# A change to a kernel

A Trainium2 kernel in raw Bass. Each change is traced through the code before it is run; then its result is given, and at the end why.

## The inputs

The reference program's inputs, by name, type and shape:

~~~text
x: float32 [256, 512]
src: int32 [4352]
dst: int32 [4352]
edge_weight: float32 [4352]
L0_gnn_W: float32 [512, 512]
L0_gnn_b: float32 [512]
L0_mix_W_qkv: float32 [512, 1536]
L0_mix_random_matrix: float32 [64, 32]
L0_mix_W_out: float32 [512, 512]
L0_mix_b_out: float32 [512]
L0_ffn_Wg: float32 [512, 8]
L0_ffn_bg: float32 [8]
L0_ffn_W1: float32 [8, 512, 64]
L0_ffn_b1: float32 [8, 64]
L0_ffn_W2: float32 [8, 64, 512]
L0_ffn_b2: float32 [8, 512]
L1_gnn_weight: float32 [512, 512]
L1_gnn_bias: float32 [512]
L1_mix_w_qkv: float32 [1536, 512]
L1_mix_b_qkv: float32 [1536]
L1_mix_w_proj: float32 [512, 512]
L1_mix_b_proj: float32 [512]
L1_mix_w_feat: float32 [256, 512]
L1_ffn_ln1_g: float32 [512]
L1_ffn_ln1_b: float32 [512]
L1_ffn_Wr: float32 [512, 64]
L1_ffn_codebook: float32 [64, 64]
L1_ffn_W1: float32 [64, 512, 64]
L1_ffn_b1: float32 [64, 64]
L1_ffn_W2: float32 [64, 64, 512]
L1_ffn_b2: float32 [64, 512]
L1_ffn_Ws1: float32 [512, 1024]
L1_ffn_bs1: float32 [1024]
L1_ffn_Ws2: float32 [1024, 512]
L1_ffn_bs2: float32 [512]
L1_ffn_ffln_g: float32 [512]
L1_ffn_ffln_b: float32 [512]
L1_ffn_Wf1: float32 [512, 64]
L1_ffn_bf1: float32 [64]
L1_ffn_Wf2: float32 [64, 512]
L1_ffn_bf2: float32 [512]
~~~

## The kernel

This version passes the check below. Parts that the changes do not touch are left out, as marked.

~~~python
from contextlib import ExitStack
import numpy as np
import concourse.bass as bass
from concourse import mybir
ALU = mybir.AluOpType
ACT = mybir.ActivationFunctionType
F32 = mybir.dt.float32
F32R = mybir.dt.float32r
F16 = mybir.dt.float16
I32 = mybir.dt.int32
U32 = mybir.dt.uint32
P = 128
T = 256
D = 512
NT = T // P
KT = D // P
# ... lines 17 to 21 left out
E0 = 8
E1 = 64
DFF = 64
# ... lines 25 to 41 left out
SLOTS = 4
RAWS = 4
UNSPLIT = 2
V0, GNN0, OUT0, UP0, DOWN0, GNN1, K1, Q1, V1, PROJ1, FFN1 = range(11)
# ... lines 46 to 56 left out
BODY = 4
LAPS = (len(FFN1_ORDER) - STEADY) // BODY
assert SLOTS == BODY and RAWS == BODY
def at(n, lap, step):
    return n if lap is None else lap * step + n
def raw_index(i):
# ... lines 63 to 69 stand in the diff
SMALL = HD + KT * E0
ST_FEAT, ST_RF = 0, KT * M1
# ... lines 72 to 81 stand in the diff
    "bn": LN, "mv": LN, "var": LN, "rstd": LN, "xn": NORMS,
    "turned": NORMS, "hi": CUTS, "lo": CUTS,
# ... lines 84 to 90 stand in the diff
    stage, _, what = name.rpartition("_")
    before = 0
    for other, times in SERIES.get(what, ()):
        if other == stage:
            return f"all_{what}", before
        before += times
    return name, 0
def nth(name, n):
    return series(name)[1] + n
# ... lines 100 to 105 left out
def gnn_kernel(nc, x, edges, stream, cols, small, bg, rows0, rows1, codebook, b2_0, b2_1, wf2, out):
    with ExitStack() as ctx:
# ... lines 108 to 110 left out
        def sem(name):
            name = series(name)[0]
            if name not in sems:
                sems[name] = ctx.enter_context(nc.semaphore(name))
            return sems[name]
        bank = [ctx.enter_context(nc.psum_tensor(f"bank{i}", [P, 512], F32)) for i in range(8)]
        raw = sb("raw", [P, RAWS, 2048])
        w_hi = [sb(f"w_hi{i}", [P, 2048], F32R) for i in range(SLOTS)]
        w_lo = [sb(f"w_lo{i}", [P, 2048], F32R) for i in range(SLOTS)]
# ... lines 120 to 123 left out
        xn = sb("xn", [P, NT, D])
        xT_hi = sb("xT_hi", [P, 1024], F32R)
        xT_lo = sb("xT_lo", [P, 1024], F32R)
# ... lines 127 to 130 left out
        wide_hi = sb("wide_hi", [P, 2048], F32R)
        wide_lo = sb("wide_lo", [P, 2048], F32R)
# ... lines 133 to 137 left out
        fb = sb("fb", [P, 1024])
        adj_hi = sb("adj_hi", [P, 2, 512], F32R)
        adj_lo = sb("adj_lo", [P, 2, 512], F32R)
        sel = sb("sel", [P, (GROUPS - SHARED_GROUPS) * P], F16)
        rows = sb("rows", [P, 3, D])
        colsb = sb("colsb", [P, COLS])
        smr = sb("small_raw", [P, SMALL])
        b2s = sb("b2s", [E1 + 1, D])
        wf2s = sb("wf2s", [P, D])
        cbs = sb("cbs", [64, E1])
        bgs = sb("bgs", [P, E0])
        ident = sb("ident", [P, P])
# ... lines 150 to 155 left out
        ones = sb("ones", [P, P], F32R)
# ... lines 157 to 168 left out
        lg = sb("logits", [P, NT, E1])
# ... lines 170 to 172 left out
        topf = sb("topf", [P, NT, 8])
        wk = sb("wk", [P, NT, 8])
        comb = sb("comb", [P, NT, P])
        comb2 = xn[:, 1, 0:NT * P].rearrange("p (n e) -> p n e", n=NT)
        combT = blockmask
        combT16 = iota[:, 0:T // 2].bitcast(F16)
        rT = xn[0:64, 0, 0:T]
        iota2 = smr[:, 0:64].bitcast(F16)
# ... lines 181 to 195 left out
        def tile_of(t, tt):
            return t[:, 0:KT * T].rearrange("p (k t) -> p k t", k=KT)[:, :, tt * P:(tt + 1) * P]
        def tile_of_bank(b):
            return bank[b][:, :].rearrange("p (k t) -> p k t", k=KT)
        def values(t, tt, at=0, to=D // 2):
# ... lines 201 to 207 left out
        def _(sp):
            sp.dma_start(edge_i[:, 2, :], edges[:, 2, :]).then_inc(sem("ew_in"), 16)
            for tt in range(NT):
                sp.dma_start(xs[:, tt, :], x[tt * P:(tt + 1) * P, :]).then_inc(sem(f"x{tt}_in"), 16)
            def load(r, lap=None):
                if r >= RAWS + UNSPLIT:
                    sp.wait_ge(sem("raw_used"), at(r - RAWS - UNSPLIT + 1, lap, BODY))
                elif r >= RAWS:
                    sp.wait_ge(sem("fold_done"), nth("fold_done", 2 * (r - RAWS) + 2))
                sp.dma_start(raw[:, r % RAWS, :], stream[at(r, lap, BODY)]).then_inc(sem(f"raw_in{r % RAWS}"), 16)
            sp.dma_start(smr[:, :], small).then_inc(sem("small_in"), 16)
            load(0)
# ... lines 220 to 226 stand in the diff
            sp.dma_start(cbs[:, :], codebook).then_inc(sem("codebook_in"), 16)
            sp.dma_start(rows[:, 0:2, :], rows1[0:2, :].partition_broadcast(P)).then_inc(sem("rows1_in"), 16)
            steady = N_RAW - LAPS * BODY
            for r in range(3, steady):
                load(r)
                if r == 10:
                    sp.wait_ge(sem("o_done"), nth("o_done", 2))
                    sp.dma_start(rows[:, ROW_V1, :], rows1[ROW_V1, :].partition_broadcast(P))\
                      .then_inc(sem("v1_row_in"), 16)
                if r == 14:
                    sp.wait_ge(sem("ffn0_out"), 2)
                    sp.dma_start(b2s[0:E1, :], b2_1).then_inc(sem("b2_1_in"), 16)
                    sp.wait_ge(sem("wf2_zero"), 1)
                    sp.dma_start(wf2s[64:P, :], wf2).then_inc(sem("wf2_in"), 16)
                    sp.dma_start(wf2s[0:1, :], rows1[4:5, :]).then_inc(sem("wf2_in"), 16)
# ... lines 242 to 244 left out
            sp.wait_ge(sem("y_done"), 2)
            sp.dma_start(out[0:P, :], xs[:, 0, :]).then_inc(sem("stored"), 16)
            for h in range(2):
                a = slice(h * 256, (h + 1) * 256)
                sp.wait_ge(sem("y_done"), 3 + h)
                sp.dma_start(out[P:2 * P, a], xs[:, 1, a]).then_inc(sem("stored"), 16)
            sp.wait_ge(sem("stored"), 16 * 3)
        @block.gpsimd
        def _(pool):
            pool.memset(mhalf[:, :], -0.5).then_inc(sem("mhalf_made"), 1)
            pool.memset(ident[:, :], 0.0).then_inc(sem("zeroed"), 1)
# ... lines 256 to 272 left out
            def base1():
                pool.wait_ge(sem("rows1_in"), 16)
                for n, row in enumerate((ROW_GNN1, ROW_PROJ1)):
                    for tt in range(NT):
# ... lines 277 to 280 left out
                        pool.tensor_tensor(base[:, tt, :], (base if n else xs)[:, tt, :], rows[:, row, :],
                                           ALU.add).then_inc(sem("base1"), 1)
# ... lines 283 to 295 left out
            pool.memset(fb[0:64, 0:T], 1.0).then_inc(sem("f2_ones"), 1)
            rsqrt("ln5")
        def weights_ready(eng, i, lap=None):
            eng.wait_ge(sem("raw_used"), at(raw_index(i) - UNSPLIT + 1, lap, BODY))
        @block.tensor
        def _(pe):
# ... lines 302 to 305 left out
            def early(o, parts, late, first=True):
                for k, (a_hi, a_lo, b_hi, b_lo) in enumerate(parts):
                    pe.matmul(o, a_hi, b_hi, start=(first and k == 0), stop=False)
                    if late == "a":
                        pe.matmul(o, a_hi, b_lo, start=False, stop=False)
                    else:
                        pe.matmul(o, a_lo, b_hi, start=False, stop=False)
            def after_low(o, parts, late, event, n):
                pe.wait_ge(sem(event), nth(event, n))
                for k, (a_hi, a_lo, b_hi, b_lo) in enumerate(parts):
                    x, y = (a_lo, b_hi) if late == "a" else (a_hi, b_lo)
                    ins = pe.matmul(o, x, y, start=False, stop=(k == len(parts) - 1))
                return ins
            def grouped(o, parts, late, event, n, first=True):
                early(o, parts, late, first)
                return after_low(o, parts, late, event, n)
            def token_parts(t_hi, t_lo, i, tt):
                return [(t_hi[:, kt * T + tt * P:kt * T + (tt + 1) * P], t_lo[:, kt * T + tt * P:kt * T + (tt + 1) * P],
                         w_hi[i % SLOTS][:, kt * D:(kt + 1) * D], w_lo[i % SLOTS][:, kt * D:(kt + 1) * D])
                        for kt in range(KT)]
            def keep_clock(n, b, operand):
                for _ in range(n):
                    pe.matmul(bank[b][:, :], operand[:, 0:P], operand[:, 0:512], start=True, stop=True)
            def turn(tag, tt, halved=False):
                pe.wait_ge(sem(f"{tag}_xn"), nth(f"{tag}_xn", tt + 1))
                for kt in range(KT):
                    b = bank[(4 if halved and kt >= KT // 2 else 6) + tt]
                    ins = pe.transpose(b[:, kt * P:(kt + 1) * P], xn[:, tt, kt * P:(kt + 1) * P], ident[:, :])
                ins.then_inc(sem(f"{tag}_turned"), 1)
# ... lines 335 to 431 left out
            for tt in range(NT):
                for h in range(2):
                    a = slice(tt * P, (tt + 1) * P)
                    pe.matmul(bank[3][:, 384 + 2 * tt:386 + 2 * tt], adj_hi[:, h, a], ones[:, 0:2], start=(h == 0), stop=False)
                    ins = pe.matmul(bank[3][:, 384 + 2 * tt:386 + 2 * tt], adj_lo[:, h, a], ones[:, 0:2], start=False,
                                    stop=(h == 1))
            ins.then_inc(sem("deg_done"), 1)
            pe.wait_ge(sem("pr_b_lo"), nth("pr_b_lo", 1))
            aggregate("agg0_done", 0, 0)
# ... lines 441 to 451 stand in the diff
                    .then_inc(sem("o_done"), 1)
            def spread(tag, g, n, lap=None):
                if g:
                    pe.wait_ge(sem(f"{tag}_act_lo"), at(nth(f"{tag}_act_lo", 2 * g - 2), lap, BODY))
                units = sel[:, n * P:(n + 1) * P] if lap is None else sel[:, bass.ds(lap * (2 * P) + n * P, P)]
                pe.matmul(bank[6 + g % 2][:, 0:T], units, combT16[:, :], start=True, stop=True)\
                  .then_inc(sem(f"{tag}_spread"), 1)
            def up_part(tag, i, g, j, mm):
                for kt in range(KT):
                    a = slice(kt * D + (2 * j + mm) * P, kt * D + (2 * j + mm + 1) * P)
                    b = slice(kt * T, (kt + 1) * T)
                    ins = mm3(bank[2 + j][:, mm * T:(mm + 1) * T], w_hi[i % SLOTS][:, a],
                              w_lo[i % SLOTS][:, a], xT_hi[:, b], xT_lo[:, b], kt == 0, kt == KT - 1)
                if mm == 1:
                    ins.then_inc(sem(f"{tag}_up"), 1)
            def up_half(tag, i, g, j, lap=None):
                weights_ready(pe, i, lap)
                if g:
                    pe.wait_ge(sem(f"{tag}_act"), at(nth(f"{tag}_act", 4 * g - 2 + 2 * j), lap, 2 * BODY))
# ... lines 471 to 482 left out
            def down(tag, i, g, lap=None):
                weights_ready(pe, i, lap)
                for j in range(2):
                    pe.wait_ge(sem(f"{tag}_act_lo"), at(nth(f"{tag}_act_lo", 2 * g + j + 1), lap, BODY))
# ... lines 487 to 489 left out
                    ins.then_inc(sem(f"{tag}_down"), 1)
            def last_down(tag, i, g, b2_in, experts):
                weights_ready(pe, i)
                pe.wait_ge(sem(b2_in), 16)
                pe.wait_ge(sem("shared_in"), 16)
# ... lines 495 to 511 stand in the diff
                pe.wait_ge(sem("ln1_full"), tt + 1)
                for kt in range(KT):
                    a = slice(kt * T + tt * P, kt * T + (tt + 1) * P)
# ... lines 515 to 551 stand in the diff
            turn("ln2", 0)
            pe.wait_ge(sem("ln2_hi"), nth("ln2_hi", 1))
            early(bank[0][:, :], first, "a")
            turn("ln2", 1)
            after_low(bank[0][:, :], first, "a", "ln2_lo", 1).then_inc(sem("s_done"), 1)
            pe.wait_ge(sem("ln2_hi"), nth("ln2_hi", 2))
            pe.wait_ge(sem("x2"), 2)
            grouped(bank[1][:, :], token_parts(xT_hi, xT_lo, GNN1, 1), "a", "ln2_lo", 2).then_inc(sem("s_done"), 1)
# ... lines 560 to 687 left out
        def _(act):
# ... lines 689 to 691 left out
            def high_block(i, lap=None):
                r = raw_index(i)
                act.wait_ge(sem(f"raw_in{r % RAWS}"), at(nth(f"raw_in{r % RAWS}", 16 * (r // RAWS + 1)), lap, 16))
                if i >= SLOTS:
                    event, n = last_use(i - SLOTS)
                    act.wait_ge(sem(event), at(nth(event, n), lap, BODY))
                act.activation(w_hi[i % SLOTS][:, :], raw[:, r % RAWS, :], ACT.Copy).then_inc(sem("hi_cut"), 1)
            def high_static():
                r = RAW_STATIC
                act.wait_ge(sem("static_scaled"), 1)
                act.activation(st_hi[:, :], raw[:, r % RAWS, 0:STATIC], ACT.Copy).then_inc(sem("static_hi_cut"), 1)
            def high(tag, o, i, wait, n, scale=1.0):
                act.wait_ge(sem(wait), nth(wait, n))
                act.activation(o, i, ACT.Copy, scale=scale).then_inc(sem(f"{tag}_hi"), 1)
            def high_turned(tag, o, tt):
                high(tag, tile_of(o, tt), tile_of_bank(6 + tt), f"{tag}_turned", tt + 1)
# ... lines 708 to 722 left out
            for j in range(ET):
# ... lines 724 to 738 left out
                if j == 21:
                    high("q", qf_hi[:, :], fb[:, 0:512], "q_f", 1)
                if j == 22:
                    elu_exp("k", fb[:, 512:1024], xn[:, 0, :])
                if j == 23:
                    high("k", kf_hi[:, :], xn[:, 1, :], "k_f", 1)
                if j in (25, 29):
# ... lines 746 to 752 stand in the diff
                high("adj", adj_hi[:, h, :], bank[h][:, :], "hot_used", ET)
            high("kv", wide_hi[:, 0:2 * ZW], fb[:, 0:2 * ZW], "ksums", 2)
            high("pr_b", pr_hi[:, D:2 * D], bank[7][:, :], "g_b_done", 1)
            high_block(3)
            for tt in range(NT):
                high_turned("z", v_hi, tt)
# ... lines 759 to 761 left out
            for tt in range(NT):
                act.wait_ge(sem("ln1_turned"), nth("ln1_turned", tt + 1))
                act.activation(tile_of(fb, tt), tile_of_bank(6 + tt), ACT.Copy).then_inc(sem("ln1_full"), 1)
                high_turned("ln1", xT_hi, tt)
            for tt in range(NT):
                act.wait_ge(sem("negmax0"), tt + 1)
                act.activation(pe_[:, tt, 0:E0], lg[:, tt, 0:E0], ACT.Exp, bias=wk[:, tt, 0:1],
                               accum_out=wk[:, tt, 1:2]).then_inc(sem("sum0"), 1)
            def hidden(tag, func, g, col, lap=None):
                for j in range(2):
                    act.wait_ge(sem(f"{tag}_up"), at(nth(f"{tag}_up", 2 * g + j + 1), lap, BODY))
                    if g:
                        act.wait_ge(sem(f"{tag}_act_lo"), at(nth(f"{tag}_act_lo", 2 * g - 1 + j), lap, BODY))
                    for mm in range(2):
                        c = col + 4 * g + 2 * j + mm
                        bias = colsb[:, c:c + 1] if lap is None else colsb[:, bass.ds(lap * 8 + c, 1)]
# ... lines 778 to 785 stand in the diff
                high_turned("ln2", xT_hi, tt)
            high_block(8)
            for tt in range(NT):
                high("sup", pr_hi[:, tt * D:(tt + 1) * D], bank[tt][:, :], "s_done", tt + 1)
            for name, n, f, sq in (("k1", 0, fa, flat(xn)), ("q1", 1, fb, fa)):
                for h in range(2):
                    a = slice(h * 512, (h + 1) * 512)
                    high(name, wide_hi[:, n * 1024 + h * 512:n * 1024 + (h + 1) * 512], f[:, a], f"{name}_f",
# ... lines 794 to 825 left out
            act.activation(rT[:, :], bank[4][0:64, 0:T], ACT.Copy).then_inc(sem("rT"), 1)
# ... lines 827 to 830 left out
            for tt in range(NT):
                act.wait_ge(sem("negmax1"), tt + 1)
                act.activation(wk[:, tt, 2:4], top[:, tt, 0:2], ACT.Exp, bias=wk[:, tt, 0:1],
                               accum_out=wk[:, tt, 1:2]).then_inc(sem("sum1"), 1)
# ... lines 835 to 855 left out
        def _(dve):
            def stats(tag, tile, tt, event, n):
# ... lines 858 to 862 left out
                if tag == "ln3":
                    dve.tensor_scalar(ve2[:, tt:tt + 1], mv[:, tt, 1:2], 1.0 + LN_EPS, LN_EPS * LN_EPS, ALU.mult,
                                      ALU.add).then_inc(sem("normed_var"), 1)
# ... lines 866 to 871 left out
            def low(tag, o, i, hi, n=1):
                dve.wait_ge(sem(f"{tag}_hi"), nth(f"{tag}_hi", n))
                dve.tensor_tensor(o, i, f32(hi), ALU.subtract).then_inc(sem(f"{tag}_lo"), 1)
            def low_turned(tag, lo, hi, tt):
                low(tag, tile_of(lo, tt), tile_of_bank(6 + tt), tile_of(hi, tt), tt + 1)
# ... lines 877 to 890 left out
            for tt in range(NT):
                dve.tensor_copy(values(v_hi, tt, D // 2, VW), ones32[:, 0:1].unsqueeze(2).to_broadcast([P, 2, 2]))
                dve.tensor_scalar(values(v_lo, tt, D // 2, VW), ones32[:, 0:1].unsqueeze(2).to_broadcast([P, 2, 2]),
                                  0.0, None, ALU.mult).then_inc(sem("value_ones"), 1)
# ... lines 895 to 902 left out
            def hot_source(j):
                if j >= HOTS:
                    dve.wait_ge(sem("hot_used"), j - HOTS + 1)
                dve.tensor_scalar(hots[j % HOTS][:, T:2 * T], iota[:, :], edge_f[:, 0, j:j + 1], None,
                                  ALU.is_equal).then_inc(sem("hot_src"), 1)
# ... lines 908 to 923 left out
            for j in range(ET):
# ... lines 925 to 931 left out
                    stats("ln0", x_tiles[j - 3], j - 3, f"x{j - 3}_in", 16)
                if j in (5, 6):
                    normalize("ln0", x_tiles[j - 5], j - 5, xn_tiles[j - 5])
# ... lines 935 to 938 left out
                if j == 27:
                    dve.wait_ge(sem("heads_made"), 1)
                    dve.wait_ge(sem("pcol_made"), 1)
                    dve.tensor_scalar(blockmask[:, :], blockmask[:, :], pcol[:, 1:2], None,
                                      ALU.is_equal).then_inc(sem("blockmask"), 1)
                if j == 28:
# ... lines 945 to 947 left out
                    dve.tensor_scalar(pcol[64:P, 2:3], pcol[64:P, 0:1], -64.0, None, ALU.add).then_inc(sem("pmod"), 1)
                    dve.wait_ge(sem("pmod"), 1)
                    dve.tensor_scalar(sel[:, :], sel[:, :], pcol[:, 2:3], pcol[:, 3:4], ALU.is_equal,
                                      ALU.mult).then_inc(sem("sel_made"), 1)
# ... lines 952 to 956 left out
                if j == 21:
                    dve.wait_ge(sem("q_exp"), 1)
                    dve.scalar_tensor_tensor(out=fb[:, 0:512], in0=bank[2][:, :], scalar=0.0, in1=fa[:, 512:1024],
                                             op0=ALU.max, op1=ALU.add).then_inc(sem("q_f"), 1)
                if j == 22:
                    dve.wait_ge(sem("k_done"), nth("k_done", 1))
                    dve.tensor_scalar(fb[:, 512:1024], bank[3][:, :], 0.0, None, ALU.min).then_inc(sem("k_min"), 1)
                    low("q", qf_lo[:, :], fb[:, 0:512], qf_hi[:, :])
                if j == 23:
                    dve.wait_ge(sem("k_exp"), 1)
                    dve.scalar_tensor_tensor(out=xn[:, 1, :], in0=bank[3][:, :], scalar=0.0, in1=xn[:, 0, :],
                                             op0=ALU.max, op1=ALU.add).then_inc(sem("k_f"), 1)
                if j == 24:
                    low("k", kf_lo[:, :], xn[:, 1, :], kf_hi[:, :])
                if j in (26, 30):
# ... lines 972 to 978 stand in the diff
            dve.wait_ge(sem("blockmask"), 1)
            dve.wait_ge(sem("q_lo"), nth("q_lo", 1))
            for m in range(2):
                dve.tensor_tensor(fb[:, m * ZW:m * ZW + 256], bank[2 + m][:, 0:256], blockmask[:, :],
                                  ALU.mult).then_inc(sem("kv_f"), 1)
                dve.tensor_tensor(fb[:, m * ZW + 256:(m + 1) * ZW], blockmask[:, 0:256:HD],
                                  bank[2 + m][:, 256:257].to_broadcast([P, 4]), ALU.mult).then_inc(sem("ksums"), 1)
# ... lines 986 to 989 left out
            for tt in range(NT):
# ... lines 991 to 993 left out
                for m in range(2):
                    dve.tensor_scalar(nrm[:, tt, 4 * m:4 * m + 4], z_banks[tt][m][:, 256:ZW], NORM_EPS, None,
                                      ALU.add).then_inc(sem("nrm"), 1)
# ... lines 997 to 1008 left out
            for tt in range(NT):
                low_turned("z", v_lo, v_hi, tt)
            dve.wait_ge(sem("degr"), 1)
            for tt in range(NT):
                dve.wait_ge(sem("agg0_done"), nth("agg0_done", tt + 1))
                dve.scalar_tensor_tensor(out=base[:, tt, :], in0=bank[tt][:, :], scalar=degr[:, tt:tt + 1],
# ... lines 1015 to 1029 stand in the diff
                dve.wait_ge(sem(f"top{n}"), nth(f"top{n}", tt + 1))
                dve.tensor_scalar(wk[:, tt, 0:1], top[:, tt, 0:1], -1.0, None, ALU.mult).then_inc(sem(f"negmax{n}"), 1)
                dve.max_index(topi[:, tt, :], top[:, tt, :], lg[:, tt, 0:w]).then_inc(sem(f"topi{n}"), 1)
                dve.wait_ge(sem(f"topi{n}"), nth(f"topi{n}", tt + 1))
                dve.tensor_copy(topf[:, tt, 0:k], topi[:, tt, 0:k]).then_inc(sem(f"topf{n}"), 1)
            def spread_halves(n, b):
                dve.wait_ge(sem(f"comb{n}_turned"), nth(f"comb{n}_turned", 1))
                dve.tensor_scalar(combT16[64:P, :], b[64:P, 0:T], LO_SCALE, None, ALU.mult)\
                   .then_inc(sem(f"comb{n}_hi"), 1)
                dve.tensor_copy(combT16[0:64, :], b[0:64, 0:T])
                dve.wait_ge(sem(f"comb{n}_hi"), nth(f"comb{n}_hi", 1))
                dve.scalar_tensor_tensor(out=combT16[64:P, :], in0=b[64:P, 0:T], scalar=LO_SCALE,
                                         in1=combT16[64:P, :], op0=ALU.mult, op1=ALU.subtract)\
                   .then_inc(sem(f"comb{n}_16"), 1)
                if n:
# ... lines 1045 to 1065 stand in the diff
                    o = slice((g % 2) * 1024 + j * 512, (g % 2) * 1024 + (j + 1) * 512)
                    dve.wait_ge(sem(f"{tag}_act"), at(nth(f"{tag}_act", 4 * g + 2 * j + 2), lap, 2 * BODY))
                    if g:
                        dve.wait_ge(sem(f"{tag}_act_lo"), at(nth(f"{tag}_act_lo", 2 * g - 1 + j), lap, BODY))
                    if routed:
                        n = g - (SHARED_GROUPS if tag == "ffn1" else 0)
                        dve.wait_ge(sem(f"{tag}_spread"), at(nth(f"{tag}_spread", n + 1), lap, BODY // 2))
                        dve.tensor_tensor(fb[:, a].rearrange("p (m t) -> p m t", m=2),
                                          fa[:, a].rearrange("p (m t) -> p m t", m=2),
                                          bank[6 + g % 2][:, 0:T].unsqueeze(1).to_broadcast([P, 2, T]), ALU.mult)\
                           .then_inc(sem(f"{tag}_scaled"), 1)
                        dve.wait_ge(sem(f"{tag}_scaled"), at(nth(f"{tag}_scaled", 2 * n + j + 1), lap, BODY))
                    else:
                        dve.tensor_scalar(wide_hi[:, o], fa[:, a], SHARED_SCALE, None, ALU.mult)\
                           .then_inc(sem(f"{tag}_act_hi"), 1)
                        dve.wait_ge(sem(f"{tag}_act_hi"), nth(f"{tag}_act_hi", 2 * g + j + 1))
                        dve.scalar_tensor_tensor(out=wide_lo[:, o], in0=fa[:, a], scalar=SHARED_SCALE,
                                                 in1=f32(wide_hi[:, o]), op0=ALU.mult, op1=ALU.subtract)\
                           .then_inc(sem(f"{tag}_act_lo"), 1)
                        continue
                    if g >= 2:
                        dve.wait_ge(sem(f"{tag}_down"), at(nth(f"{tag}_down", 2 * (g - 2) + j + 1), lap, BODY))
                    dve.tensor_copy(wide_hi[:, o], fb[:, a]).then_inc(sem(f"{tag}_act_hi"), 1)
# ... lines 1089 to 1095 stand in the diff
            dve.tensor_tensor(f1_raw, f1_raw, colsb[:, COL_FF_G:COL_FF_G + KT].unsqueeze(2).to_broadcast([P, KT, 64]),
                              ALU.mult).then_inc(sem("static_scaled"), 1)
# ... lines 1098 to 1103 stand in the diff
                stats("ln2", x_tiles[tt], tt, "x2", tt + 1)
                if tt == 1:
                    low_turned("ln2", xT_lo, xT_hi, 0)
                normalize("ln2", x_tiles[tt], tt, xn_tiles[tt])
            low_turned("ln2", xT_lo, xT_hi, 1)
# ... lines 1109 to 1114 left out
            def negative_norms(n, name):
                dve.wait_ge(sem(f"{name}_norm"), 1)
                dve.tensor_scalar(nrm[:, n, 0:2], bank[7][:, 8 * n:8 * n + 2], -0.5, None,
                                  ALU.mult).then_inc(sem(f"{name}_nb"), 1)
            for name, n, f, sq, col in (("k1", 0, fa, flat(xn), COL_BK), ("q1", 1, fb, fa, COL_BQ)):
                for h in range(2):
                    dve.wait_ge(sem(f"{name}_done"), nth(f"{name}_done", h + 1))
                    for mm in range(2):
                        m = 2 * h + mm
                        dve.tensor_scalar(f[:, m * T:(m + 1) * T], bank[2 + 2 * n + h][:, mm * T:(mm + 1) * T],
                                          colsb[:, col + m:col + m + 1], None, ALU.add).then_inc(sem(f"{name}_f"), 1)
# ... lines 1126 to 1130 left out
                dve.tensor_tensor(sq[:, 0:512], sq[:, 0:512], sq[:, 512:1024], ALU.add).then_inc(sem(f"{name}_sum"), 1)
                dve.wait_ge(sem(f"{name}_sum"), 1)
                dve.tensor_tensor(sq[:, 0:T], sq[:, 0:T], sq[:, T:2 * T], ALU.add).then_inc(sem(f"{name}_sum"), 1)
# ... lines 1134 to 1167 left out
            for tt in range(NT):
                dve.wait_ge(sem("agg1_done"), nth("agg1_done", tt + 1))
                dve.wait_ge(sem("base1"), 4)
                dve.tensor_tensor(base[:, tt, :], bank[tt][:, :], base[:, tt, :], ALU.add).then_inc(sem("mixed1"), 1)
            dve.wait_ge(sem("denr1"), 1)
            def affine(tag, g, b, tt):
                dve.wait_ge(sem(f"{tag}_turned"), nth(f"{tag}_turned", tt + 1))
                for kt in range(KT // 2):
                    dve.tensor_scalar(fb[:, kt * T + tt * P:kt * T + (tt + 1) * P],
                                      bank[6 + tt][:, kt * P:(kt + 1) * P], colsb[:, g + kt:g + kt + 1],
                                      colsb[:, b + kt:b + kt + 1], ALU.mult, ALU.add).then_inc(sem(f"{tag}_affine"), 1)
            for tt in range(NT):
# ... lines 1180 to 1187 left out
                dve.tensor_scalar(xn[:, tt, :], xs[:, tt, :], mv[:, tt, 0:1], rstd2[:, tt:tt + 1], ALU.subtract,
                                  ALU.mult).then_inc(sem("ln4_xn"), 1)
            affine("ln4", COL_LN_G, COL_LN_B, 1)
            for tt in range(NT):
                low("ln4", tile_of(xT_lo, tt), tile_of(fb, tt), tile_of(xT_hi, tt), tt + 1)
            for tt in range(NT):
                dve.wait_ge(sem("ln3_rstd"), nth("ln3_rstd", tt + 1))
                dve.tensor_scalar(gain[:, tt:tt + 1], rstd[:, tt:tt + 1], 1.0, None, ALU.add)
                dve.tensor_scalar(shift[:, tt:tt + 1], mv[:, tt, 0:1], rstd[:, tt:tt + 1], -1.0, ALU.mult,
                                  ALU.mult).then_inc(sem("shift"), 1)
            low_block(11)
            dve.wait_ge(sem("lg1_done"), nth("lg1_done", 1))
            dve.tensor_scalar(lg[:, :, :], bank[5][:, 0:NT * E1].rearrange("p (t e) -> p t e", t=NT), 1.0 / TEMP,
                              None, ALU.mult).then_inc(sem("lg1"), 1)
# ... lines 1202 to 1204 left out
            for tt in range(NT):
                dve.wait_ge(sem("sum1"), tt + 1)
                dve.reciprocal(wk[:, tt, 4:5], wk[:, tt, 1:2]).then_inc(sem("score1"), 1)
# ... lines 1208 to 1212 left out
                for k, c in enumerate((comb, comb2)):
                    dve.tensor_scalar(c[:, tt, :], iota2[:, :], topf[:, tt, k:k + 1], wk[:, tt, 5 + k:6 + k],
                                      ALU.is_equal, ALU.mult).then_inc(sem("picked"), 1)
                dve.wait_ge(sem("picked"), 2 * tt + 2)
                dve.tensor_tensor(comb[:, tt, :], comb[:, tt, :], comb2[:, tt, :], ALU.add).then_inc(sem("comb1"), 1)
# ... lines 1218 to 1235 left out
            def residual(tt):
                dve.wait_ge(sem("base2"), 2)
                dve.tensor_tensor(base[:, tt, :], base[:, tt, :], bank[tt][:, :], ALU.add).then_inc(sem("base3"), 1)
# ... lines 1239 to 1244 left out
                normalize("ln5", bank[tt][:, :], tt, xn_tiles[tt])
            low_turned("ln5", xT_lo, xT_hi, 1)
            residual(1)
            for n, (b, tt, c0, c1) in enumerate(((4, 0, 0, D // 2), (3, 0, D // 2, D), (5, 1, 0, D // 2),
# ... lines 1249 to 1251 left out
                dve.tensor_tensor(xs[:, tt, c0:c1], bank[b][:, 0:c1 - c0], base[:, tt, c0:c1],
                                  ALU.add).then_inc(sem("y_done"), 1)
def blocks_of(m):
    return m.reshape(KT, P, -1).transpose(1, 0, 2).reshape(P, -1)
def interleaved(m):
    e, h, c = m.shape
    return m.reshape(e, h // UNITS, UNITS, c).transpose(1, 0, 2, 3).reshape(e * h, c)
def kernel(**inputs):
    import concourse.bacc as bacc
    from concourse.bass_utils import run_bass_kernel_spmd
    w = {k: np.asarray(v) for k, v in inputs.items()}
# ... lines 1263 to 1269 stand in the diff
    for kind, g in FFN1_ORDER:
        if g < SHARED_GROUPS:
            blocks.append(ws1[:, g * D:(g + 1) * D] if kind == "up" else ws2[g * D:(g + 1) * D])
        else:
            e = slice((g - SHARED_GROUPS) * D // DFF, (g - SHARED_GROUPS + 1) * D // DFF)
            blocks.append(interleaved(w1[e].transpose(0, 2, 1)).T if kind == "up" else interleaved(w2[e]))
    static = np.zeros((P, 2048), np.float32)
    static[:, ST_FEAT:ST_RF] = blocks_of(w["L1_mix_w_feat"].T)
    static[:, ST_RF:ST_RF + KT * P] = blocks_of(np.concatenate([w["L1_ffn_Wr"], w["L1_ffn_Wf1"]], 1))
# ... lines 1279 to 1287 stand in the diff
        cols[:, at:at + v.shape[1]] = v
    cols[64:P, COL_BF1] = w["L1_ffn_bf1"]
    small = np.zeros((P, SMALL), np.float32)
    small[0:HD, 0:FD] = small[HD:P, FD:HD] = w["L0_mix_random_matrix"]
    small[:, SM_WG:] = blocks_of(w["L0_ffn_Wg"])
    arrays = {
# ... lines 1294 to 1300 stand in the diff
        "wf2": w["L1_ffn_Wf2"],
    }
    arrays = {k: np.ascontiguousarray(v) for k, v in arrays.items()}
    nc = bacc.Bacc("TRN2", target_bir_lowering=False, num_devices=1)
    aps = {k: nc.dram_tensor(k, v.shape, mybir.dt.from_np(v.dtype), kind="ExternalInput").ap()
# ... lines 1306 to 1310 left out
~~~

## The check

Each version is built for the chip and then run in the instruction-level simulator with its race detector on. The run must end, and the outputs must be finite and agree with the reference within bounds. A version can fail by a data race, a semaphore race, a deadlock, NaN or inf, wrong values, a read of memory that it has not written, or a refusal by the build. The simulator fills memory that was never written with NaN and refuses most reads of bytes that still belong to an earlier tile. The race detector takes semaphore waits and drains, with what follows from them, as order. Queue order serves between TensorE's matmuls and transposes, except in the row-tile case below; on another engine it does not order a compute instruction's write after an earlier compute instruction's read, whatever the distance. It also counts as data races, when nothing orders them, two engines on one PSUM bank and 32-partition quadrant, reads included; two matmuls from different row tiles of one tiling mode into one bank and quadrant; and two Pool instructions in which different Q7 cores both read or both write the same 16 partitions, the cores being counted from each operand's start partition. A wait on an engine's compute instruction covers its earlier compute instructions. Most reads of SBUF or PSUM bytes last written under another tensor's name are refused, padding included.

## Change 1, to the kernel above

~~~diff
--- before.py
+++ after.py
@@ -63,7 +63,7 @@
     return UNSPLIT + i + (1 if i >= STATIC_AT else 0)
 RAW_STATIC = UNSPLIT + STATIC_AT
 N_RAW = UNSPLIT + BLOCKS + 1
-COL_B1_0, COL_LN_G, COL_LN_B, COL_FF_G, COL_FF_B, COL_BK, COL_BQ, COL_B1 = 0, 4, 8, 12, 16, 20, 24, 28
+COL_LN_G, COL_LN_B, COL_FF_G, COL_FF_B, COL_BK, COL_BQ, COL_B1 = 0, 4, 8, 12, 16, 20, 24
 COL_BF1 = COL_B1 + 4 * GROUPS
 COLS = COL_BF1 + 1
 SM_R, SM_WG = 0, HD
@@ -72,10 +72,11 @@
 STATIC = ST_RF + KT * P
 ROW_GNN1, ROW_PROJ1 = 0, 1
 ROW_V1 = 2
-NORMS = (("ln0", 2), ("z", 2), ("ln1", 2), ("ln2", 2), ("ln4", 2), ("ln5", 2))
+UNIT_ROW = 32
+NORMS = (("ln0", 2), ("z", 2), ("ln1", 2), ("h0", 2), ("ln2", 2), ("ln4", 2), ("ln5", 2))
 LN = (("ln0", 2), ("ln1", 2), ("ln2", 2), ("ln3", 2), ("ln5", 2))
 CUTS = (("ln0", 2), ("fold", 4), ("q", 1), ("k", 1), ("v", 2), ("rows", 1), ("pr_a", 1), ("adj", 2), ("kv", 1), ("pr_b", 1),
-        ("z", 2), ("ln1", 2),
+        ("z", 2), ("ln1", 2), ("h0", 2),
         ("ln2", 2), ("sup", 2), ("k1", 2), ("q1", 2), ("kp", 1), ("v1", 2), ("qp", 1), ("kv1", 2), ("y1", 2),
         ("ln4", 2), ("ln5", 2))
 SERIES = {
@@ -84,7 +85,7 @@
     "f": (("q", 1), ("k", 1), ("kv", 2), ("k1", 4), ("q1", 4), ("v1", 2)),
     "done": (("fold", 4), ("q", 1), ("k", 1), ("v", 2), ("g_a", 1), ("kv", 1), ("g_b", 1), ("z", 2),
              ("agg0", 2), ("o", 2),
-             ("lg0", 1), ("s", 2), ("k1", 2), ("q1", 2), ("v1", 2), ("ksum1", 1),
+             ("lg0", 2), ("s", 2), ("k1", 2), ("q1", 2), ("v1", 2), ("ksum1", 1),
              ("kv1", 2), ("p1", 2), ("r", 1), ("lg1", 1)),
 }
 def series(name):
@@ -220,7 +221,7 @@
             sp.dma_start(bgs[:, :], bg[0, :].partition_broadcast(P)).then_inc(sem("bg_in"), 16)
             load(1)
             sp.dma_start(colsb[:, :], cols).then_inc(sem("cols_in"), 16)
-            sp.dma_start(rows[0:2, ROW_V1, :], rows0).then_inc(sem("rows0_in"), 16)
+            sp.dma_start(rows[0:UNIT_ROW + 1, ROW_V1, :], rows0).then_inc(sem("rows0_in"), 16)
             load(2)
             sp.dma_start(b2s[0:E0, :], b2_0).then_inc(sem("b2_0_in"), 16)
             sp.dma_start(b2s[E1:E1 + 1, :], rows1[3:4, :]).then_inc(sem("shared_in"), 16)
@@ -441,11 +442,13 @@
             for tt in range(NT):
                 turn("z", tt)
             aggregate("agg0_done", 0, 1)
+            def row_sum(b, k):
+                pe.matmul(b[:, :], ones[k, :], wide_hi[k, 1024:1024 + D], start=True, stop=False)
+                pe.matmul(b[:, :], ones[k, :], wide_lo[k, 1024:1024 + D], start=False, stop=False)
             weights_ready(pe, OUT0)
             pe.wait_ge(sem("rows_lo"), nth("rows_lo", 1))
             for tt in range(NT):
-                pe.matmul(bank[2 + tt][:, :], ones[0:2, :], wide_hi[0:2, 1024:1024 + D], start=True, stop=False)
-                pe.matmul(bank[2 + tt][:, :], ones[0:2, :], wide_lo[0:2, 1024:1024 + D], start=False, stop=False)
+                row_sum(bank[2 + tt], slice(0, 2))
             for tt in range(NT):
                 pe.wait_ge(sem("z_hi"), nth("z_hi", tt + 1))
                 grouped(bank[2 + tt][:, :], token_parts(v_hi, v_lo, OUT0, tt), "a", "z_lo", tt + 1, False)\
@@ -495,17 +498,15 @@
                 pe.wait_ge(sem(f"comb{tag[-1]}_T"), 1)
                 def biases(tt):
                     pe.matmul(bank[tt][:, :], combT[0:experts, tt * P:(tt + 1) * P], b2s[0:experts, :],
-                              start=(g == 0), stop=False)
+                              start=False, stop=False)
                 biases(0)
                 for tt in range(NT):
                     for m in range(KT):
                         if tt == 0 and m % 2 == 0:
-                            if m and g == 0:
-                                biases(1)
                             pe.wait_ge(sem(f"{tag}_act_lo"), nth(f"{tag}_act_lo", 2 * g + m // 2 + 1))
                         ins = down_part(i, g, tt, m, False, m == KT - 1)
                     ins.then_inc(sem(f"{tag}_out"), 1)
-                    if tt == 0 and g:
+                    if tt == 0:
                         biases(1)
             pe.wait_ge(sem("mixed0"), NT)
             def logits0(tt):
@@ -515,37 +516,52 @@
                     b = slice(SM_WG + kt * E0, SM_WG + (kt + 1) * E0)
                     ins = pe.matmul(bank[4][:, 8 + tt * 8:16 + tt * 8], fb[:, a], smr[:, b], start=(kt == 0),
                                     stop=(kt == KT - 1))
-                return ins
+                ins.then_inc(sem("lg0_done"), 1)
+            pe.wait_ge(sem("x1"), 1)
+            row_sum(bank[2], slice(UNIT_ROW, UNIT_ROW + 1))
             pe.wait_ge(sem("cols_in"), 16)
             pe.wait_ge(sem(f"raw_in{RAW_STATIC % RAWS}"), nth(f"raw_in{RAW_STATIC % RAWS}", 16 * (RAW_STATIC // RAWS + 1)))
-            keep_clock(9, 0, adj_hi[:, 0, :])
-            turn("ln1", 0)
             for kt in range(KT):
                 a = slice(ST_RF + kt * P, ST_RF + (kt + 1) * P)
                 ins = pe.matmul(bank[4][:, 0:1], raw[:, RAW_STATIC % RAWS, a], colsb[:, COL_FF_B + kt:COL_FF_B + kt + 1],
                                 start=(kt == 0), stop=(kt == KT - 1))
             ins.then_inc(sem("shift_done"), 1)
+            keep_clock(4, 0, adj_hi[:, 0, :])
+            turn("ln1", 0)
+            logits0(0)
+            weights_ready(pe, UP0)
+            units = [token_parts(xT_hi, xT_lo, UP0, tt) for tt in range(NT)]
+            pe.wait_ge(sem("ln1_hi"), nth("ln1_hi", 1))
+            early(bank[2][:, :], units[0], "a", False)
             turn("ln1", 1)
-            logits0(0)
-            logits0(1).then_inc(sem("lg0_done"), 1)
-            weights_ready(pe, UP0)
+            after_low(bank[2][:, :], units[0], "a", "ln1_lo", 1).then_inc(sem("ffn0_up"), 1)
             pe.wait_ge(sem("x1"), 2)
+            row_sum(bank[3], slice(UNIT_ROW, UNIT_ROW + 1))
+            logits0(1)
             pe.wait_ge(sem("ln1_hi"), nth("ln1_hi", 2))
-            first = [(w_hi[UP0 % SLOTS][:, kt * D:kt * D + P], w_lo[UP0 % SLOTS][:, kt * D:kt * D + P],
-                      xT_hi[:, kt * T:(kt + 1) * T], xT_lo[:, kt * T:(kt + 1) * T]) for kt in range(KT)]
-            early(bank[2][:, 0:T], first, "b")
-            after_low(bank[2][:, 0:T], first, "b", "ln1_lo", 2)
-            up_part("ffn0", UP0, 0, 0, 1)
-            for tt in range(NT):
+            early(bank[3][:, :], units[1], "a", False)
+            turn("h0", 0)
+            after_low(bank[3][:, :], units[1], "a", "ln1_lo", 2).then_inc(sem("ffn0_up"), 1)
+            def expert_bias(tt):
                 pe.wait_ge(sem("comb0"), tt + 1)
-                ins = pe.transpose(bank[5][:, tt * P:(tt + 1) * P], comb[:, tt, :], ident[:, :])
-            ins.then_inc(sem("comb0_turned"), 1)
-            up_part("ffn0", UP0, 0, 1, 0)
-            pe.wait_ge(sem("comb0_16"), 1)
-            pe.wait_ge(sem("sel_made"), 1)
-            spread("ffn0", 0, 0)
-            up_part("ffn0", UP0, 0, 1, 1)
-            last_down("ffn0", DOWN0, 0, "b2_0_in", E0)
+                if tt:
+                    pe.wait_ge(sem("comb0_T"), tt)
+                pe.transpose(bank[5][0:E0, 0:P], comb[:, tt, 0:E0], ident[:, :]).then_inc(sem("comb0_turned"), 1)
+                pe.wait_ge(sem("comb0_T"), tt + 1)
+                pe.matmul(bank[tt][:, :], combT[0:E0, tt * P:(tt + 1) * P], b2s[0:E0, :], start=True, stop=False)
+            weights_ready(pe, DOWN0)
+            pe.wait_ge(sem("b2_0_in"), 16)
+            units = [[(wide_hi[:, m * T + tt * P:m * T + (tt + 1) * P], wide_lo[:, m * T + tt * P:m * T + (tt + 1) * P],
+                       w_hi[DOWN0 % SLOTS][:, m * D:(m + 1) * D], w_lo[DOWN0 % SLOTS][:, m * D:(m + 1) * D])
+                      for m in range(KT)] for tt in range(NT)]
+            expert_bias(0)
+            pe.wait_ge(sem("h0_hi"), nth("h0_hi", 1))
+            early(bank[0][:, :], units[0], "a", False)
+            turn("h0", 1)
+            after_low(bank[0][:, :], units[0], "a", "h0_lo", 1).then_inc(sem("ffn0_out"), 1)
+            expert_bias(1)
+            pe.wait_ge(sem("h0_hi"), nth("h0_hi", 2))
+            grouped(bank[1][:, :], units[1], "a", "h0_lo", 2, False).then_inc(sem("ffn0_out"), 1)
             pe.wait_ge(sem("x2"), 1)
             weights_ready(pe, GNN1)
             first = token_parts(xT_hi, xT_lo, GNN1, 0)
@@ -746,7 +762,7 @@
                     tt = (j - 25) // 4
                     high("v", values(v_hi, tt), halves(bank[4 + tt]), "v_done", tt + 1)
                 if j == 30:
-                    high("rows", wide_hi[0:2, 1024:1024 + D], rows[0:2, ROW_V1, :], "rows0_in", 16)
+                    high("rows", wide_hi[0:UNIT_ROW + 1, 1024:1024 + D], rows[0:UNIT_ROW + 1, ROW_V1, :], "rows0_in", 16)
                 if j == 31:
                     high("pr_a", pr_hi[:, 0:D], bank[6][:, :], "g_a_done", 1)
             for h in range(2):
@@ -778,8 +794,11 @@
                         act.activation(fa[:, j * 512 + mm * T:j * 512 + (mm + 1) * T],
                                        bank[2 + j][:, mm * T:(mm + 1) * T], func,
                                        bias=bias).then_inc(sem(f"{tag}_act"), 1)
+            for tt in range(NT):
+                act.wait_ge(sem("comb0_turned"), tt + 1)
+                act.activation(combT[0:E0, tt * P:(tt + 1) * P], bank[5][0:E0, 0:P], ACT.Copy).then_inc(sem("comb0_T"), 1)
+                high_turned("h0", wide_hi, tt)
             act.wait_ge(sem("cols_in"), 16)
-            hidden("ffn0", ACT.Relu, 0, COL_B1_0)
             high_static()
             high_block(7)
             for tt in range(NT):
@@ -972,7 +991,8 @@
                     tt = (j - 26) // 4
                     low("v", values(v_lo, tt), halves(bank[4 + tt]), values(v_hi, tt), tt + 1)
                 if j == 31:
-                    low("rows", wide_lo[0:2, 1024:1024 + D], rows[0:2, ROW_V1, :], wide_hi[0:2, 1024:1024 + D])
+                    low("rows", wide_lo[0:UNIT_ROW + 1, 1024:1024 + D], rows[0:UNIT_ROW + 1, ROW_V1, :],
+                        wide_hi[0:UNIT_ROW + 1, 1024:1024 + D])
                 if j == 32:
                     low("pr_a", pr_lo[:, 0:D], bank[6][:, :], pr_hi[:, 0:D])
             dve.wait_ge(sem("kv_done"), nth("kv_done", 1))
@@ -1015,15 +1035,17 @@
                                          in1=xs[:, tt, :], op0=ALU.mult, op1=ALU.add).then_inc(sem("mixed0"), 1)
             low_block(3)
             low_block(4)
+            def low_ln1(tt):
+                dve.wait_ge(sem("ln1_full"), tt + 1)
+                low("ln1", tile_of(xT_lo, tt), tile_of(fb, tt), tile_of(xT_hi, tt), tt + 1)
             for tt in range(NT):
                 dve.wait_ge(sem("o_done"), nth("o_done", tt + 1))
                 dve.wait_ge(sem("mixed0"), tt + 1)
                 dve.tensor_tensor(xs[:, tt, :], bank[2 + tt][:, :], base[:, tt, :], ALU.add).then_inc(sem("x1"), 1)
                 stats("ln1", x_tiles[tt], tt, "x1", tt + 1)
+                if tt == 1:
+                    low_ln1(0)
                 normalize("ln1", x_tiles[tt], tt, xn_tiles[tt])
-            for tt in range(NT):
-                dve.wait_ge(sem("ln1_full"), tt + 1)
-                low("ln1", tile_of(xT_lo, tt), tile_of(fb, tt), tile_of(xT_hi, tt), tt + 1)
             def select(n, tt, k):
                 w = (E0, E1)[n]
                 dve.max(top[:, tt, :], lg[:, tt, 0:w]).then_inc(sem(f"top{n}"), 1)
@@ -1045,21 +1067,36 @@
                     dve.memset(combT[E1:E1 + 1, :], SHARED_SCALE)
                 dve.tensor_copy(combT[0:64, :], b[0:64, 0:T]).then_inc(sem(f"comb{n}_T"), 1)
             dve.wait_ge(sem("bg_in"), 16)
-            dve.wait_ge(sem("lg0_done"), nth("lg0_done", 1))
-            dve.tensor_tensor(lg[:, :, 0:E0], bank[4][:, 8:24].rearrange("p (t e) -> p t e", t=NT),
-                              bgs[:, :].unsqueeze(1).to_broadcast([P, NT, E0]), ALU.add).then_inc(sem("lg0"), 1)
-            dve.wait_ge(sem("lg0"), 1)
             dve.wait_ge(sem("iota2_made"), 1)
-            for tt in range(NT):
+            def gate_pick(tt):
+                dve.wait_ge(sem("lg0_done"), nth("lg0_done", tt + 1))
+                dve.tensor_tensor(lg[:, tt, 0:E0], bank[4][:, 8 + tt * 8:16 + tt * 8], bgs[:, :],
+                                  ALU.add).then_inc(sem("lg0"), 1)
+                dve.wait_ge(sem("lg0"), tt + 1)
                 select(0, tt, 1)
-            for tt in range(NT):
+            def gate_weight(tt):
                 dve.wait_ge(sem("sum0"), tt + 1)
                 dve.reciprocal(wk[:, tt, 2:3], wk[:, tt, 1:2]).then_inc(sem("score0"), 1)
                 dve.wait_ge(sem("score0"), tt + 1)
                 dve.wait_ge(sem("topf0"), tt + 1)
-                dve.tensor_scalar(comb[:, tt, :], iota2[:, :], topf[:, tt, 0:1], wk[:, tt, 2:3], ALU.is_equal,
+                dve.tensor_scalar(comb[:, tt, 0:E0], iota2[:, 0:E0], topf[:, tt, 0:1], wk[:, tt, 2:3], ALU.is_equal,
                                   ALU.mult).then_inc(sem("comb0"), 1)
-            spread_halves(0, bank[5])
+            def gated_units(tt):
+                dve.wait_ge(sem("ffn0_up"), tt + 1)
+                dve.wait_ge(sem("comb0"), tt + 1)
+                dve.wait_ge(sem("ln1_turned"), nth("ln1_turned", tt + 1))
+                dve.scalar_tensor_tensor(out=xn[:, tt, :].rearrange("p (e c) -> p e c", e=E0),
+                                         in0=bank[2 + tt][:, :].rearrange("p (e c) -> p e c", e=E0), scalar=0.0,
+                                         in1=comb[:, tt, 0:E0].unsqueeze(2).to_broadcast([P, E0, DFF]),
+                                         op0=ALU.max, op1=ALU.mult).then_inc(sem("h0_xn"), 1)
+            gate_pick(0)
+            low_ln1(1)
+            gate_weight(0)
+            gated_units(0)
+            gate_pick(1)
+            gate_weight(1)
+            low_turned("h0", wide_lo, wide_hi, 0)
+            gated_units(1)
             def hidden(tag, g, routed, lap=None):
                 for j in range(2):
                     a = slice(j * 512, (j + 1) * 512)
@@ -1089,7 +1126,6 @@
                     dve.wait_ge(sem(f"{tag}_act_hi"), at(nth(f"{tag}_act_hi", 2 * g + j + 1), lap, BODY))
                     dve.tensor_tensor(wide_lo[:, o], fb[:, a], f32(wide_hi[:, o]), ALU.subtract)\
                        .then_inc(sem(f"{tag}_act_lo"), 1)
-            hidden("ffn0", 0, True)
             dve.wait_ge(sem("shift_done"), 1)
             dve.wait_ge(sem("cols_in"), 16)
             f1_raw = raw[:, RAW_STATIC % RAWS, ST_RF:ST_RF + KT * P].rearrange("p (k c) -> p k c", k=KT)[:, :, 64:P]
@@ -1098,6 +1134,7 @@
             dve.tensor_tensor(colsb[64:P, COL_BF1:COL_BF1 + 1], colsb[64:P, COL_BF1:COL_BF1 + 1], bank[4][64:P, 0:1],
                               ALU.add).then_inc(sem("f1_bias"), 1)
             low_block(5)
+            low_turned("h0", wide_lo, wide_hi, 1)
             for tt in range(NT):
                 dve.wait_ge(sem("ffn0_out"), tt + 1)
                 dve.tensor_tensor(xs[:, tt, :], bank[tt][:, :], xs[:, tt, :], ALU.add).then_inc(sem("x2"), 1)
@@ -1263,7 +1300,7 @@
     qkv0, qkv1 = w["L0_mix_W_qkv"], w["L1_mix_w_qkv"]
     blocks = [
         qkv0[:, 0:D].T, qkv0[:, D:2 * D].T, qkv0[:, 2 * D:], w["L0_gnn_W"].T, w["L0_mix_W_out"],
-        interleaved(w["L0_ffn_W1"].transpose(0, 2, 1)).T, interleaved(w["L0_ffn_W2"]), w["L1_gnn_weight"],
+        w["L0_ffn_W1"].transpose(1, 0, 2).reshape(D, E0 * DFF), w["L0_ffn_W2"].reshape(E0 * DFF, D), w["L1_gnn_weight"],
         qkv1[0:D].T, qkv1[D:2 * D].T, qkv1[2 * D:].T, w["L1_mix_w_proj"].T,
     ]
     ws1, ws2, w1, w2 = w["L1_ffn_Ws1"], w["L1_ffn_Ws2"], w["L1_ffn_W1"], w["L1_ffn_W2"]
@@ -1279,9 +1316,10 @@
     packed = [blocks_of(b) for b in blocks]
     packed.insert(RAW_STATIC, static)
     cols = np.zeros((P, COLS), np.float32)
-    b1_0 = interleaved(w["L0_ffn_b1"][:, :, None])
+    rows0 = np.zeros((UNIT_ROW + 1, D), np.float32)
+    rows0[0], rows0[1], rows0[UNIT_ROW] = w["L0_gnn_b"], w["L0_mix_b_out"], w["L0_ffn_b1"].reshape(E0 * DFF)
     b1 = np.concatenate([interleaved(b[:, :, None]) for b in w["L1_ffn_b1"].reshape(-1, D // DFF, DFF)])
-    for at, v in ((COL_B1_0, b1_0), (COL_LN_G, w["L1_ffn_ln1_g"]), (COL_LN_B, w["L1_ffn_ln1_b"]),
+    for at, v in ((COL_LN_G, w["L1_ffn_ln1_g"]), (COL_LN_B, w["L1_ffn_ln1_b"]),
                   (COL_FF_G, w["L1_ffn_ffln_g"]), (COL_FF_B, w["L1_ffn_ffln_b"]), (COL_BK, w["L1_mix_b_qkv"][0:D]),
                   (COL_BQ, w["L1_mix_b_qkv"][D:2 * D]), (COL_B1, w["L1_ffn_bs1"]), (COL_B1 + 8, b1)):
         v = v.reshape(-1, P).T
@@ -1294,7 +1332,7 @@
         "x": w["x"], "edges": np.stack([w["src"].reshape(P, ET), w["dst"].reshape(P, ET),
                                         w["edge_weight"].reshape(P, ET).view(np.int32)], 1), "stream": np.stack(packed), "cols": cols, "small": small,
         "bg": w["L0_ffn_bg"].reshape(1, E0),
-        "rows0": np.stack([w["L0_gnn_b"], w["L0_mix_b_out"]]),
+        "rows0": rows0,
         "rows1": np.stack([w["L1_gnn_bias"], w["L1_mix_b_proj"], w["L1_mix_b_qkv"][2 * D:], w["L1_ffn_bs2"],
                            w["L1_ffn_bf2"]]),
         "codebook": w["L1_ffn_codebook"].T, "b2_0": w["L0_ffn_b2"], "b2_1": w["L1_ffn_b2"],
~~~

### Trace

1. The hunks in order.
- Constants: `COL_B1_0` goes, the other columns shift down by 4. `UNIT_ROW = 32`. Series "h0" joins `NORMS` and `CUTS`, and `lg0` done becomes 2.
- SP: the rows0 DMA fills `rows[0:33, ROW_V1, :]`.
- PE: `row_sum(b, k)` is factored out. `last_down` drops its g == 0 case.
- PE layer 0: `row_sum` at partition 32 into banks 2 and 3, `logits0` per tile into bank 4, units into banks 2 and 3, `turn("h0")`, `expert_bias` through bank 5 into banks 0 and 1.
- ACT: a 33-row cut of rows. `comb0_T` copies and `high_turned("h0", wide_hi, tt)` replace `hidden("ffn0")`.
- DVE: a 33-row low cut, `low_ln1`, `gate_pick`, `gate_weight`, `gated_units`, h0 lows. `spread_halves(0)` and `hidden("ffn0")` are gone.
- Host: W1 and W2 plain expert-major, `rows0` a (33, 512) zero array with rows 0, 1 and 32 filled.

2. Columns. `cols` is packed by name, so the host and the kernel shift together. `COLS` shrinks by 4 and no fixed number remains on a printed line.

3. Who writes row 32 of `wide_hi`? The DMA fills 33 partitions of `rows`, from an array with 33 rows. ACT cuts `wide_hi[0:33, 1024:1536]` behind `rows0_in` 16. DVE writes the same rows of `wide_lo` behind `rows_hi`. PE waits `rows_lo`. The kv cut writes `wide_hi[:, 0:2*ZW]`, below column 1024, and `tile_of(wide_hi, tt)` ends at column 1024. Row 32 therefore survives until both late `row_sum` calls. The later `ROW_V1` DMA waits `o_done` 2, which follows the PE wait on `rows_lo`. This closes.

4. Do the row tiles collide? `row_sum(bank[2 + tt], slice(0, 2))` works from row tile 0 and `slice(32, 33)` from row tile 32, into the same banks. The Trainium skill's page on PSUM says that different row tiles of one mode may not write one bank and quadrant together. For bank 2, PE incremented `o_done`, DVE waited for it and incremented `x1` to 1, and PE runs `pe.wait_ge(sem("x1"), 1)` before the new write. For bank 3 the wait is `x1` 2. The chain orders both pairs, and also orders the DVE reads before the overwrites.

5. Accumulation in banks 2 and 3. `row_sum` starts with start=True, then `early(..., "a", False)` and `after_low` add, the last with stop=True. Transposes between them go to bank 6 or 7, logits to bank 4. The has_written bits of banks 2 and 3 are not cleared midway. In banks 0 and 1 `expert_bias` starts and the units add. `biases(0)` in `last_down` now has start=False, and its remaining use has g > 0, as the old expression gave.

6. Bank 5. The transpose writes `bank[5][0:8, 0:128]` and increments `comb0_turned`. ACT waits tt+1, copies to `combT[0:8]` and increments `comb0_T`. For tt = 1, PE waits `comb0_T` 1 before the second transpose into the same bytes. The bias matmul waits `comb0_T` tt+1. No PE write meets an ACT read there.

7. Bank 4, the former joint logits. Formerly both `logits0` calls preceded one `lg0_done`, and DVE read columns 8:24 once. Now each call ends in `ins.then_inc(sem("lg0_done"), 1)`, writing columns 8:16 for tt = 0 and 16:24 for tt = 1, all in bank 4, all four quadrants. DVE `gate_pick(0)` waits `lg0_done` 1 and reads `bank[4][:, 8:16]`. Is the PE write of `logits0(1)` held until that read ends?

8. PE's waits between the two calls are: the weight wait for UP0 (`raw_used`), `ln1_hi` 1, `ln1_xn` 2 inside `turn("ln1", 1)`, `ln1_lo` 1, `x1` 2, and `ln1_full` 2 inside `logits0(1)`. On DVE the order is x1 of tile 0, stats, normalize; x1 of tile 1, stats, `low_ln1(0)` (`ln1_lo` 1), `normalize("ln1", ..., 1)` (`ln1_xn` 2). Only after these come the `bg_in` and `iota2_made` waits and `gate_pick(0)`. So `ln1_lo` 1, `x1` 2 and `ln1_xn` 2 all fire before the bank 4 read.

9. Could ACT carry the order? `ln1_full` 2 and `ln1_hi` 1 come from ACT instructions that wait only on `ln1_turned` here. ACT's first gate wait, `negmax0`, comes after both. `raw_used` for UP0 concerns block 5, whose folds stand at `low_block(3)`, `low_block(4)` and `low_block(5)`. The new UP0 wait was already in the passing code ahead of the gate, and block 5 has its `low_block(5)` printed after the gate. Does that change the count?

10. `weights_ready(pe, UP0)` uses UP0 = 3 by the `range(11)` order, so its block is 3 and is cut by `low_block(3)`, before the gate. DOWN0 = 4 is cut by `low_block(4)`. Neither wait covers `gate_pick(0)`, so step 9's block number is corrected and its conclusion stands.

11. The pair from step 7 thus has no ordering path: DVE's read needs `lg0_done` 1, already given, and PE's `logits0(1)` needs nothing after the read. The columns are disjoint, but the Trainium skill's PSUM page makes a collision a matter of bank and quadrant, any address. The check counts two engines there as a data race. With `lg0` waited by no PE line before `logits0(1)`, nothing closes it.

12. Deadlock. PE reaches `lg0_done` 2 before `turn("h0", 0)`. DVE gives `h0_xn` 1 after `ffn0_up` 1 and `comb0` 1. ACT takes `negmax0` 2 after `gate_pick(1)`, then `comb0_turned` 1, `h0_hi` 1. DVE's `low_turned("h0", ..., 0)` then passes, `gated_units(1)` gives `h0_xn` 2, PE turns tile 1, and the last low follows `static_scaled` and `low_block(5)`. No cycle appears.

13. Values. The relu is max(0, units + b1), then times the gate weight per expert of 64 columns; W2 rows are expert-major to match. `gated_units` has one PSUM input and the broadcast gate in SBUF, which is legal.

14. Weighed: the arithmetic, row tiles, bank 5 and waiting cycles close. The unordered bank 4 pair, DVE's read in `gate_pick(0)` against PE's `logits0(1)`, remains, and by missing order it exists on every schedule. The forecast is a data race as the first failure.

Verdict before the run: it fails with a data race (chance of passing: 5 in 100).

### Result

The version failed with a data race.

~~~text
PsumBankConflict: PSUM bank conflict (core 0): PE WRITE(bank4) and the earlier DVE READ(bank4) both use PSUM bank 4, partitions 0-31, and nothing orders them: the earlier instruction is DVE instruction #176 and engine PE is only synchronized with DVE instructions through #175.
Prior Instruction I-2299 : DVE TensorTensor wait:S[all_done]>=18 out=[dt.float32@logits_set:[[128, 128], [1, 8]]] in=[dt.float32@bank4_set+8:[[512, 128], [1, 8]], dt.float32@bgs_set:[[8, 128], [1, 8]]] op=AluOpType.add  update:S[lg0]++1
Current Instruction I-746 :  PE Matmult wait:S[ln1_full]>=2 out=[dt.float32@bank4_set+16:[[512, 128], [1, 8]]] in=[dt.float32@small_raw_set+64:[[96, 128], [1, 8]], dt.float32@fb_set+128:[[1024, 128], [1, 128]]] start_tensor_calc=True stop_tensor_calc=False tile_size=(128, 128) tile_position=(0, 0) 
~~~

## Why change 1 failed

Another version passed the same check. Against the failing version:

~~~diff
--- before.py
+++ after.py
@@ -514,7 +514,7 @@
                 for kt in range(KT):
                     a = slice(kt * T + tt * P, kt * T + (tt + 1) * P)
                     b = slice(SM_WG + kt * E0, SM_WG + (kt + 1) * E0)
-                    ins = pe.matmul(bank[4][:, 8 + tt * 8:16 + tt * 8], fb[:, a], smr[:, b], start=(kt == 0),
+                    ins = pe.matmul(bank[(4, 1)[tt]][:, 8:16], fb[:, a], smr[:, b], start=(kt == 0),
                                     stop=(kt == KT - 1))
                 ins.then_inc(sem("lg0_done"), 1)
             pe.wait_ge(sem("x1"), 1)
@@ -1070,7 +1070,7 @@
             dve.wait_ge(sem("iota2_made"), 1)
             def gate_pick(tt):
                 dve.wait_ge(sem("lg0_done"), nth("lg0_done", tt + 1))
-                dve.tensor_tensor(lg[:, tt, 0:E0], bank[4][:, 8 + tt * 8:16 + tt * 8], bgs[:, :],
+                dve.tensor_tensor(lg[:, tt, 0:E0], bank[(4, 1)[tt]][:, 8:16], bgs[:, :],
                                   ALU.add).then_inc(sem("lg0"), 1)
                 dve.wait_ge(sem("lg0"), tt + 1)
                 select(0, tt, 1)
~~~

`logits0` now ends in `ins.then_inc(sem("lg0_done"), 1)`, and tile 1's call is moved behind the tile 0 unit matmuls. After the first increment (`all_done` 18: 17 earlier ones plus 1), `gate_pick(0)` reads `bank[4][:, 8:16]`. `logits0(1)` writes columns 16:24 of the same bank. Between the calls PE waits only for the `raw_used` count of `UP0` (block 3, whose `low_block(3)` precedes the gate), `ln1_xn` 2, `ln1_lo` 1, `x1` 2 and, on ACT, `ln1_hi` 1 and `ln1_full` 2. DVE issues its share of these before the read, so PE is synchronized through #175 and the read is #176.

The original kernel ran both calls before one `lg0_done`, so the single DVE read followed every logits write.

The deciding rule is stated by the check and by the Trainium skill's page on PSUM: two engines may not be on one bank and quadrant together, even at disjoint columns. The repair's `bank[(4, 1)[tt]]`, in both the write and the read, puts tile 1 in bank 1. That removes the shared bank and so cures the race. Bank 1 is free by `mixed0`, and `expert_bias(1)` restarts it only after `comb0` 2, which follows the read.

A chip can be harmed too: if the accesses overlap, that page gives error 1004 and wrong data read. Not run on a chip.

The trace in hindsight. Steps 7, 8 and 11 decided it: they name the same DVE read and PE write as the message, and step 8's list of waits is complete on recount. Step 9 is false at "block 5": `UP0` is 3 in `range(11)`, cut by `low_block(3)`. Step 10 corrects it and the conclusion stands. Step 9 is also false that the `UP0` wait stood "ahead of the gate" in the passing code: there `weights_ready(pe, UP0)` came after both `logits0` calls and the `lg0_done` increment. That does not change the outcome either. Step 5's "its remaining use has g > 0" rests on a left-out call of `last_down`. The pass of the repaired version supports the closings on row tiles, bank 5, row 32 and deadlock, in the simulator only.

To carry over. When a joint PSUM result is split into per-tile signals so that its reader starts earlier, list what the next write to that bank waits for, and check that some wait comes after the first read, even where the columns are disjoint.
